# A change to a kernel

A Trainium2 kernel in raw Bass. Each change is traced through the code before it is run; then its result is given, and at the end why.

## The inputs

The reference program's inputs, by name, type and shape:

~~~text
x: float32 [16, 64, 256]
ctx_1024: float32 [16, 1601, 256]
L0_xattn_Wq: float32 [256, 1024]
L0_xattn_Wkv: float32 [256, 2048]
L0_xattn_Wo: float32 [1024, 256]
L0_xattn_ln_g: float32 [256]
L0_xattn_ln_b: float32 [256]
L0_attn_q_heads: float32 [256, 256]
L0_attn_k_heads: float32 [256, 256]
L0_attn_v_heads: float32 [256, 256]
L0_attn_output_proj: float32 [256, 256]
L0_ffn_Wgate: float32 [256, 8]
L0_ffn_bgate: float32 [8]
L0_ffn_W1: float32 [8, 256, 512]
L0_ffn_b1: float32 [8, 512]
L0_ffn_W2: float32 [8, 256, 512]
L0_ffn_b2: float32 [8, 512]
L0_ffn_Wg: float32 [8, 512, 512]
L0_ffn_bg: float32 [8, 512]
L0_ffn_Wl: float32 [8, 512, 512]
L0_ffn_bl: float32 [8, 512]
L0_ffn_W3: float32 [8, 512, 256]
L0_ffn_b3: float32 [8, 256]
~~~

## The kernel

This version passes the check below. Parts that the changes do not touch are left out, as marked.

~~~python
from contextlib import ExitStack
import concourse.bass as bass
from concourse import mybir
F32 = mybir.dt.float32
F32R = mybir.dt.float32r
U32 = mybir.dt.uint32
I32 = mybir.dt.int32
ALU = mybir.AluOpType
ACT = mybir.ActivationFunctionType
AX_X = mybir.AxisListType.X
P = 128
B, NQ, DIM = 16, 64, 256
NK = 1601
HEADS, DH = 16, 64
TOK = B * NQ
TT = TOK // P
DC = DIM // P
PAIRS = HEADS // 2
HALF = TOK // 2
UH = HEADS // 2
UQ = UH * NQ
UNITS = 2 * B
KT = -(-NK // P)
# ... lines 24 to 35 left out
    def __init__(self, nc, sb, ps, sem, tag, x, ident, halfpow, split, xn=None):
        self.nc, self.x, self.ident, self.halfpow, self.split = nc, x, ident, halfpow, split
# ... lines 38 to 42 left out
        self.hT = sb(f"{tag}_hT", [P, DC, TOK], F32)
# ... lines 44 to 52 left out
        self.turned = sem(f"{tag}_turned")
        self.copied = sem(f"{tag}_copied")
# ... lines 55 to 81 left out
    def scalar_copy(self, act):
        for th in range(2):
            for c in range(DC):
                act.wait_ge(self.turned, 2 * th + c + 1)
                act.activation(self.hT[:, c, th * HALF:(th + 1) * HALF], self.ps[:, 2 * th + c, :],
                               ACT.Copy).then_inc(self.copied, 1)
# ... lines 88 to 99 left out
def constants(nc, ident, ones, halfpow, res_x, x, zeroed, made, x_in):
    with nc.Block() as block:
# ... lines 102 to 111 left out
        def _(sp):
            tokens = x.rearrange("b q d -> (b q) d").rearrange("(i p) d -> p i d", p=P)
# ... lines 114 to 116 left out
    def sem(name):
        kept.append(ctx.enter_context(nc.semaphore(name)))
        return kept[-1]
# ... lines 120 to 130 left out
        self.rstd, self.shift = sb("rstd", [P, KT], F32), sb("shift", [P, KT], F32)
# ... lines 132 to 157 left out
def queries(nc, res_x, x_in, ident, halfpow, Wq, WkT, QT, ctx_in, turned_in, turned_last, cx, gain, bias, ln_g, ln_b,
            g_row, gb_in, turned0, spent):
    with ExitStack() as ctx:
        sb = lambda n, s, d: ctx.enter_context(nc.sbuf_tensor(n, s, d))
        sem = collecting(nc, ctx, spent)
        bank = ctx.enter_context(nc.psum_tensor("q_banks", [P, 8, HALF], F32))
        ln = LayerNorm(nc, sb, bank[:, 0:4, :], sem, "ln1", res_x, ident, halfpow, True)
# ... lines 165 to 181 left out
        q_made, q_copied, q_high, q_low = sem("q_made"), sem("q_copied"), sem("q_high"), sem("q_low")
        k_made, k_act, k_dve = sem("k_made"), sem("k_act"), sem("k_dve")
# ... lines 184 to 187 left out
        normed = sem("f_normed")
# ... lines 189 to 402 left out
def attend(nc, ident, halfpow, ctx_in, turned_in, turned_last, cx, QT, OT, Wv, Wo, weights_in, turned0, earlier, spent):
    with ExitStack() as ctx:
        sb = lambda n, s, d: ctx.enter_context(nc.sbuf_tensor(n, s, d))
        ps = lambda n, s: ctx.enter_context(nc.psum_tensor(n, s, F32))
        sem = collecting(nc, ctx, spent)
        raw, nrm, st, ve, negmu, rstd, shift = cx.raw, cx.nrm, cx.st, cx.ve, cx.negmu, cx.rstd, cx.shift
# ... lines 409 to 418 left out
        top = sb("top", [P, UQ], F32)
        top_col_s = sb("top_col_s", [P, 4], F32)
        turned, rnow = cx.turned, sb("rnow", [P, KT], F32)
# ... lines 422 to 434 left out
        scored, copied, maxed = sem("scored"), sem("copied"), sem("maxed")
        top_turned, top_col, top_spread = sem("top_turned"), sem("top_col"), sem("top_spread")
        shifted, expd, p_high, p_low = sem("shifted"), sem("expd"), sem("p_high"), sem("p_low")
# ... lines 438 to 450 left out
        with nc.Block() as block:
            @block.sync
            def _(sp):
                def step(k):
# ... lines 455 to 460 left out
                    if (f := k.unit(-9)):
                        r, u = f
                        wait(sp, q_low, unit(r, u))
                        for c in range(DC):
                            src = QT[u * PAIRS // 2:(u + 1) * PAIRS // 2, :, c, bass.ds(r, 1), :]
# ... lines 466 to 541 left out
            def _(act):
                def step(k):
# ... lines 544 to 548 left out
                    if (f := k.back(LAG - 2)):
                        r, u, t = f
                        n = rows(t)
                        act.wait_ge(expd, slot(r, u, t) + 1)
                        wait(act, multiplied, slot(r, u, t) - (RING - 2))
                        act.activation(ph[0:n, ring(t), :], s[0:n, u, t, :], ACT.Copy).then_inc(p_high, 1)
                    if (f := k.back(LAG - 3)):
                        r, u, t = f
                        n = rows(t)
                        act.wait_ge(shifted, slot(r, u, t) + 1)
                        act.activation(s[0:n, u, t, :], s[0:n, u, t, :], ACT.Exp, scale=SCALE).then_inc(expd, 1)
                    for n, t in later(k.context(at_norm)):
# ... lines 561 to 563 left out
                        act.activation(nrm[0:m, t, :], raw[0:m, t, :], ACT.Identity, bias=shift[0:m, t:t + 1],
                                       scale=rstd[0:m, t:t + 1]).then_inc(c_norm, 1)
                    if (f := k.back(0)):
                        r, u, t = f
                        n = rows(t)
                        act.wait_ge(scored, slot(r, u, t) + 1)
# ... lines 570 to 572 left out
                        act.activation(s[0:n, u, t, :], score[0:n, slot(0, u, t) % 2, :], ACT.Copy,
                                       scale=rnow[0:n, t:t + 1]).then_inc(copied, 1)
                    for n, t in k.context(at_high):
# ... lines 576 to 580 left out
                        wait(act, scored, slot(n - 1, 1, t) + 1)
                        m = rows(t)
                        act.activation(th[:, t, :, 0:m], turned[:, t, :, 0:m], ACT.Copy).then_inc(t_high, 1)
                    if (f := k.unit(KT + LAG)):
# ... lines 585 to 587 left out
                        act.activation(o[:, u], acc[:, u], ACT.Copy).then_inc(drained, 1)
                clock(act, step)
            @block.vector
            def _(v):
                def step(k):
                    if (f := k.unit(KT + 2)):
# ... lines 594 to 596 left out
                        v.tensor_reduce(top_col_s[:, :], misc[:, u], AX_X, ALU.max).then_inc(top_col, 1)
                    if (f := k.back(LAG - 4)):
# ... lines 599 to 602 left out
                        v.tensor_tensor(s[0:n, u, t, :], s[0:n, u, t, :], misc[0:n, u], ALU.subtract
                                        ).then_inc(shifted, 1)
# ... lines 605 to 610 left out
                    if (f := k.back(1)):
                        r, u, t = f
                        n = rows(t)
                        if t == 1:
                            wait(v, top_turned, unit(r, u))
                            v.wait_ge(copied, slot(r, u, t) + 1)
                            v.tensor_tensor(top[:, :], s[:, u, 0, :], s[:, u, 1, :], ALU.max).then_inc(maxed, 1)
                        elif t > 1:
                            v.wait_ge(copied, slot(r, u, t) + 1)
                            v.wait_ge(maxed, (KT - 1) * unit(r, u) + t - 1)
                            v.tensor_tensor(top[0:n, :], top[0:n, :], s[0:n, u, t, :], ALU.max).then_inc(maxed, 1)
                    if (f := k.unit(-5)):
                        r, u = f
                        v.wait_ge(q_in, 16 * DC * (unit(r, u) + 1))
                        wait(v, scored, KT * (unit(r, u) - 1))
# ... lines 626 to 654 left out
def project_out(nc, res_x, cx, gain, bias, ones, OT, IV, earlier, spent):
    with ExitStack() as ctx:
        sb = lambda n, s, d: ctx.enter_context(nc.sbuf_tensor(n, s, d))
        ps = lambda n, s: ctx.enter_context(nc.psum_tensor(n, s, F32))
        sem = collecting(nc, ctx, spent)
# ... lines 660 to 664 left out
        at = sb("at", [P, 3, DC, B // 2, 2 * NQ], F32)
# ... lines 666 to 677 left out
        sums_in, inverted, parts_out, parts_in = sem("sums_in"), sem("inverted"), sem("parts_out"), sem("parts_in")
# ... lines 679 to 684 left out
        v_made, v_high, v_low, out_made, added = (sem("v_made"), sem("v_high"), sem("v_low"), sem("out_made"),
                                                  sem("added"))
# ... lines 687 to 691 left out
        def side(w, g, hh):
            return w[:, :, group(g).start + hh:group(g).stop:2, hh * DH:(hh + 1) * DH]
        def plain(g, hh):
            return wv[:, :, group(g).start + hh:group(g).stop:2, :]
        with nc.Block() as block:
            @block.sync
            def _(sp):
                for p in range(PAIRS):
                    sp.dma_start(sums[p * B:(p + 1) * B, :], OT[p, 0, 0]).then_inc(sums_in, 16)
                for p in range(PAIRS):
                    if p == 1:
                        sp.wait_ge(inverted, 1)
# ... lines 704 to 706 left out
                        for hh in range(2):
                            sp.dma_start(ir[hh * PAIRS:(hh + 1) * PAIRS, :].rearrange("k (b t) -> k b t", t=NQ),
                                         IV[:, :, hh * NQ:(hh + 1) * NQ]).then_inc(parts_in, 16)
# ... lines 710 to 734 left out
            def _(pe):
# ... lines 736 to 745 left out
                def values(p):
                    if p == 0:
                        pe.wait_ge(folded, 2 * DC)
                        pe.wait_ge(bias_set, 1)
                    if p % (PAIRS // 2) == 0:
                        pe.wait_ge(wv_low, 2 * (p // (PAIRS // 2) + 1))
                    for t in range(2):
                        if p == 0 and t == 0:
                            pe.wait_ge(whose_made, 1)
                            pe.wait_ge(parts_low, 1)
                        if p >= 1:
                            pe.wait_ge(i_copied, 2 * (p - 1) + t + 1)
                        cols = slice(t * HALF, (t + 1) * HALF)
                        pe.matmul(pi[:, t, :], whose_r[:, p, :], irl[:, cols], start=True, stop=False)
                        pe.matmul(pi[:, t, :], whose_r[:, p, :], irh[:, cols], start=False, stop=True
                                  ).then_inc(i_made, 1)
                        if p >= 1:
                            pe.wait_ge(v_scaled, 2 * (p - 1) + t + 1)
                        pe.wait_ge(at_low, 2 * p + t + 1)
                        for hh in range(2):
                            for c in range(DC):
                                m = three_passes(pe, pv[:, t, :], wvh[:, c, 2 * p + hh, :], wvl[:, c, 2 * p + hh, :],
                                                 ath[:, p % 2, t, c, :, hh * NQ:(hh + 1) * NQ],
                                                 atl[:, p % 2, t, c, :, hh * NQ:(hh + 1) * NQ],
                                                 hh == 0 and c == 0, hh == 1 and c == DC - 1)
                        m.then_inc(v_made, 1)
                values(0)
                for p in range(PAIRS):
                    if p + 1 < PAIRS:
                        values(p + 1)
# ... lines 776 to 778 left out
                    for i in range(TT):
                        w = slice(i * P, (i + 1) * P)
                        m = three_passes(pe, po[:, i, :], vh[:, p % 2, w], vl[:, p % 2, w], woh[:, p, :], wol[:, p, :],
                                         p == 0 and i % 2 == 0, p == PAIRS - 1, skip_group_check=True)
# ... lines 783 to 787 left out
            def _(act):
                def high_at(p, t):
                    j = 2 * p + t
                    act.wait_ge(at_in[j % 3], 16 * (j // 3 + 1))
                    if p >= 2:
                        act.wait_ge(v_made, 2 * (p - 2) + t + 1)
                    act.activation(ath[:, p % 2, t], at[:, j % 3], ACT.Copy).then_inc(at_high, 1)
                def high_weights(g):
                    act.wait_ge(h_zero, g + 1)
                    for hh in range(2):
                        act.activation(side(wvh, g, hh), plain(g, hh), ACT.Copy).then_inc(wv_high, 1)
                act.wait_ge(folded, 2 * DC)
                act.wait_ge(bias_made, 2)
                act.activation(flat[0:1, 0, :], po[0:1, 0:4, :], ACT.Copy).then_inc(bias_set, 1)
# ... lines 802 to 806 left out
                act.activation(irh[:, :], ir[:, :], ACT.Copy).then_inc(parts_high, 1)
                high_at(1, 0)
                for p in range(PAIRS):
                    for t in range(2):
                        act.wait_ge(i_made, 2 * p + t + 1)
                        wait(act, v_scaled, 2 * p + t)
                        act.activation(iv[:, :], pi[:, t, :], ACT.Copy).then_inc(i_copied, 1)
# ... lines 814 to 816 left out
                        act.activation(vh[:, p % 2, t * HALF:(t + 1) * HALF], vu[:, :], ACT.Copy
# ... lines 818 to 820 left out
                        if p == 0 and t == 1:
                            act.activation(woh[:, :, :], wo[:, :, :], ACT.Copy).then_inc(wo_high, 1)
# ... lines 823 to 829 left out
            def _(v):
                def low_at(p, t):
                    v.wait_ge(at_high, 2 * p + t + 1)
                    v.tensor_tensor(atl[:, p % 2, t], at[:, (2 * p + t) % 3], ath[:, p % 2, t].bitcast(F32),
                                    ALU.subtract).then_inc(at_low, 1)
                def low_weights(g):
                    v.wait_ge(l_zero, g + 1)
                    for hh in range(2):
                        v.wait_ge(wv_high, 2 * g + hh + 1)
                        v.tensor_tensor(side(wvl, g, hh), plain(g, hh), side(wvh, g, hh).bitcast(F32), ALU.subtract
# ... lines 840 to 842 left out
                for c in range(DC):
                    for n in range(2):
                        cols = slice(n * HALF, (n + 1) * HALF)
                        v.wait_ge(first_made, n + 1)
                        v.scalar_tensor_tensor(out=flat[:, c, cols], in0=flat[:, c, cols], scalar=gain[:, c:c + 1],
                                               in1=pv[:, n, :], op0=ALU.mult, op1=ALU.subtract).then_inc(folded, 1)
                v.wait_ge(sums_in, 16 * PAIRS)
                v.reciprocal(parts_of_one[:, :], sums[:, :]).then_inc(inverted, 1)
# ... lines 851 to 856 left out
                v.memset(wvl[:, :, group(1), :].bitcast(F32), 0.0).then_inc(l_zero, 1)
                for p in range(PAIRS):
                    for t in range(2):
                        cols = slice(t * HALF, (t + 1) * HALF)
                        v.wait_ge(i_copied, 2 * p + t + 1)
                        v.wait_ge(v_made, 2 * p + t + 1)
                        wait(v, v_low, 2 * p + t)
                        v.tensor_tensor(vu[:, :], pv[:, t, :], iv[:, :], ALU.mult).then_inc(v_scaled, 1)
                        v.wait_ge(v_high, 2 * p + t + 1)
                        v.tensor_tensor(vl[:, p % 2, cols], vu[:, :], vh[:, p % 2, cols].bitcast(F32),
                                        ALU.subtract).then_inc(v_low, 1)
                        if p == 0 and t == 0:
                            low_at(1, 1)
                        if p == 0 and t == 1:
                            low_at(2, 0)
                            low_at(2, 1)
                        if 0 < p < PAIRS - 2:
                            low_at(p + 2, t)
                    if p == 1:
                        low_weights(1)
                for i in range(TT):
                    v.wait_ge(out_made, (i | 1) + 1)
                    v.tensor_tensor(res_x[:, i, :], res_x[:, i, :], po[:, i, :], ALU.add).then_inc(added, 1)
# ... lines 880 to 885 stand in the diff
        sem = lambda n: ctx.enter_context(nc.semaphore(n))
        bank = ctx.enter_context(nc.psum_tensor("s_banks", [P, 8, HALF], F32))
        ln = LayerNorm(nc, sb, bank[:, 0:4, :], sem, "ln2", res_x, ident, halfpow, False)
# ... lines 889 to 900 stand in the diff
        inv = sb("s_inv", [P, 2, SH], F32)
        aT = sb("s_aT", [P, 2, SPAIRS, P], F32)
# ... lines 903 to 916 stand in the diff
                sp.dma_start(w[:, :, :, :], Wqkv.rearrange("n (c p) d -> p n c d", p=P)).then_inc(w_in, 16)
                sp.dma_start(wo[:, :, :], WoT.rearrange("(c p) d -> p c d", p=P)).then_inc(wo_in, 16)
                sp.wait_ge(nil_set, 1)
                flat = XG.rearrange("(p n) d -> p (n d)", p=P)
                w4 = ROWS // P * DIM // 4
                for n in range(4):
                    sp.dma_start(flat[:, n * w4:(n + 1) * w4], nil[:, :]).then_inc(cleared, 16)
# ... lines 924 to 1006 stand in the diff
                            pr = 4 * g + n
                            mm = pe.transpose(bank[:, 4 + g, n * P:(n + 1) * P],
                                              s[:, i % 4, 2 * pr:2 * pr + 2, :].rearrange("p h k -> p (h k)"), ident[:, :])
                        mm.then_inc(turned, 1)
                def outputs(i):
# ... lines 1012 to 1023 stand in the diff
                    if i >= 1:
                        pe.wait_ge(added, i)
                    for c in range(DC):
# ... lines 1027 to 1066 stand in the diff
                        if i >= 2:
# ... lines 1068 to 1106 stand in the diff
                    if i >= 2:
                        v.wait_ge(inverted, i - 1)
                        v.wait_ge(normed, i - 1)
# ... lines 1110 to 1133 stand in the diff
TOP = 2
MT = 256
TILES = (TOP * TOK + E * (MT - 1)) // MT
ROWS = TILES * MT
BIASES = 4 * FC
def route(nc, res_x, ident, ones, halfpow, Wgate, bgate, xn, share, comb, place, placef, spots, owner, earlier):
    with ExitStack() as ctx:
        sb = lambda n, s, d: ctx.enter_context(nc.sbuf_tensor(n, s, d))
        ps = lambda n, s: ctx.enter_context(nc.psum_tensor(n, s, F32))
        sem = lambda n: ctx.enter_context(nc.semaphore(n))
        bank = ps("r_banks", [P, 4, HALF])
        ln = LayerNorm(nc, sb, bank, sem, "ln3", res_x, ident, halfpow, False, xn)
        wg = sb("r_wg", [P, DC, E], F32)
        bg = sb("r_bg", [E, 1], F32)
        logitsT = sb("r_logitsT", [E, TOK], F32)
        before = sb("r_before", [P, P], F32)
        iota_e = sb("r_iota_e", [P, E], F32)
        iota_t = sb("r_iota_t", [P, TILES], F32)
        logits = sb("r_logits", [P, TT, E], F32)
        best = sb("r_best", [P, TT, 8], F32)
        which = sb("r_which", [P, TT, 8], U32)
        whichf = sb("r_whichf", [P, TT, TOP], F32)
        gap = sb("r_gap", [P, TT], F32)
        egap = sb("r_egap", [P, TT], F32)
        den = sb("r_den", [P, TT], F32)
        hot = sb("r_hot", [P, TOP, TT, E], F32)
        both = sb("r_both", [P, TT, E], F32)
# ... lines 1161 to 1165 left out
        base = sb("r_base", [P, E], F32)
# ... lines 1167 to 1171 left out
        pr = ps("r_pr", [P, TT + 1, E])
        w_in, g1, g2 = sem("r_w_in"), sem("r_g1"), sem("r_g2")
# ... lines 1174 to 1176 left out
        steps = ["max", "index", "indexf", "gap", "den", "share0", "share1", "hot", "both", "sofar", "mixed", "comb",
                 "over", "tiles1", "tiles", "end1", "end2", "ends", "base", "spot", "picked", "placef", "place",
# ... lines 1179 to 1181 left out
        at, n = {}, 0
        for name in steps:
            n += counts.get(name, 1)
            at[name] = n
        with nc.Block() as block:
# ... lines 1187 to 1191 left out
            def _(pool):
                pool.memset(before[:, :], 1.0).then_inc(g1, 1)
                pool.memset(sofar[:, 0, :], 0.0).then_inc(g2, 1)
                pool.iota(iota_e[:, :], [[1, E]], base=0, channel_multiplier=0,
                          allow_small_or_imprecise_dtypes=True).then_inc(g2, 1)
                pool.iota(spots[:, :], [[1, MT]], base=0, channel_multiplier=0,
                          allow_small_or_imprecise_dtypes=True).then_inc(g2, 1)
                pool.iota(iota_t[:, :], [[1, TILES]], base=0, channel_multiplier=0,
                          allow_small_or_imprecise_dtypes=True).then_inc(g2, 1)
                pool.wait_ge(g1, 1)
                pool.affine_select(out=before[:, :], in_=before[:, :], compare_op=ALU.is_gt, fill=0.0, base=0,
                                   pattern=[[1, P]], channel_multiplier=-1).then_inc(g2, 1)
                ln.pool_root(pool)
                clear(pool, earlier)
            @block.tensor
            def _(pe):
                ln.tensor_turn(pe)
                pe.wait_ge(w_in, 32)
                for t in range(2):
                    pe.wait_ge(ln.copied, 2 * t + 2)
                    for c in range(DC):
                        m = pe.matmul(bank[0:E, 2 * t, :], wg[:, c, :], ln.hT[:, c, t * HALF:(t + 1) * HALF],
                                      start=c == 0, stop=c == DC - 1)
                    m.then_inc(gatedT, 1)
                for i in range(TT):
                    pe.wait_ge(gT_copied, i // 4 + 1)
                    m = pe.transpose(pg[:, i, :], logitsT[:, i * P:(i + 1) * P], ident[0:E, 0:E])
                m.then_inc(gated, 1)
                pe.wait_ge(d, at["sofar"])
                pe.wait_ge(g2, 5)
                pe.matmul(pr[:, 0:TT, :], ones[:, :], sofar[:, 0:TT, :], start=True, stop=False)
                pe.matmul(pr[:, 0:TT, :], before[:, :], both[:, :, :], start=False, stop=True)
                pe.matmul(pr[:, TT, :], ones[:, :], sofar[:, TT, :], start=True, stop=True).then_inc(ranked, 1)
            @block.scalar
            def _(act):
                ln.scalar_copy(act)
                act.wait_ge(w_in, 32)
                for t in range(2):
                    act.wait_ge(gatedT, t + 1)
                    act.activation(logitsT[:, t * HALF:(t + 1) * HALF], bank[0:E, 2 * t, :], ACT.Identity,
                                   bias=bg[:, 0:1]).then_inc(gT_copied, 1)
                act.wait_ge(gated, 1)
                act.activation(logits[:, :, :], pg[:, :, :], ACT.Copy).then_inc(g_copied, 1)
                act.wait_ge(d, at["gap"])
                act.activation(egap[:, :], gap[:, :], ACT.Exp).then_inc(edone, 1)
                act.wait_ge(ranked, 1)
                act.activation(rank[:, :, :], pr[:, :, :], ACT.Copy).then_inc(r_copied, 1)
            @block.vector
            def _(v):
                done = [0]
                def after(name):
                    v.wait_ge(d, at[name])
# ... lines 1244 to 1246 left out
                ln.vector_normalise(v)
# ... lines 1248 to 1257 left out
                inc(v.tensor_scalar(den[:, :], egap[:, :], 1.0, None, ALU.add))
# ... lines 1259 to 1261 left out
                inc(v.tensor_tensor(share[:, 1, :], egap[:, :], share[:, 0, :], ALU.mult))
                v.wait_ge(g2, 5)
                for k in range(TOP):
                    inc(v.tensor_tensor(hot[:, k], whichf[:, :, k].unsqueeze(2).broadcast_to([P, TT, E]),
# ... lines 1266 to 1268 left out
                for i in range(TT):
                    v.wait_ge(d, at["both"] + i)
# ... lines 1271 to 1310 left out
def experts(nc, res_x, ident, W1, W2, Wg, Wl, W3, Bias, b3, XG, YG, xn, share, comb, place, placef, spots, owner, out):
    with ExitStack() as ctx:
        sb = lambda n, s, d: ctx.enter_context(nc.sbuf_tensor(n, s, d))
        ps = lambda n, s: ctx.enter_context(nc.psum_tensor(n, s, F32))
        sem = lambda n: ctx.enter_context(nc.semaphore(n))
# ... lines 1316 to 1341 left out
        py = ps("py", [P, MT // P, DIM])
# ... lines 1343 to 1349 left out
        turned, x_high, x_low = sem("e_turned"), sem("e_x_high"), sem("e_x_low")
# ... lines 1351 to 1355 left out
        y_made, y_copied = sem("e_y_made"), sem("e_y_copied")
# ... lines 1357 to 1376 left out
        with nc.Block() as block:
            @block.sync
            def _(sp):
                def expert(i):
                    return sp.value_load(owner[0:1, bass.ds(i, 1)], min_val=0, max_val=E - 1)
                def tile_rows(i, b):
                    if isinstance(i, int) and i == 1:
                        sp.wait_ge(sent, 16 * TT * TOP)
                    wait(sp, turned, i - 1)
# ... lines 1386 to 1395 left out
                def weights(i, n, e):
                    wait(sp, w_low[n], i)
                    ws, rows_, width = [((W1, W2), DC, F), ((Wg,), FC, F), ((Wl,), FC, F), ((W3,), FC, DIM)][n]
                    at = parts[n].start
# ... lines 1400 to 1441 left out
            def _(pe):
                def first(i, b, h):
# ... lines 1444 to 1450 left out
                    m.then_inc(turned, 1)
# ... lines 1452 to 1660 left out
        sem = lambda n: ctx.enter_context(nc.semaphore(n))
# ... lines 1662 to 1718 left out
def layer(nc, x, ctx_in, turned_in, turned_last, g_row, Wq, WkT, Wv, Wo, ln_g, ln_b, Wqkv, WoT, Wgate, bgate, W1, W2, Wg, Wl, W3, Bias, b3, out):
    scratch = lambda n, s: nc.dram_tensor(n, s, F32, kind="Internal").ap()
    QT = scratch("queries_scratch", (PAIRS, P, DC, B, 2 * NQ))
# ... lines 1722 to 1725 left out
    with ExitStack() as ctx:
        sb = lambda n, s, d: ctx.enter_context(nc.sbuf_tensor(n, s, d))
        sem = lambda n: ctx.enter_context(nc.semaphore(n))
        ident, ones, halfpow = sb("ident", [P, P], F32), sb("ones", [P, P], F32), sb("halfpow", [P, 16], F32)
        res_x = sb("res_x", [P, TT, DIM], F32)
# ... lines 1731 to 1736 left out
        with ExitStack() as rows_ctx:
            cx = Context(lambda n, s, d: rows_ctx.enter_context(nc.sbuf_tensor(n, s, d)))
# ... lines 1739 to 1741 left out
            with nc.sbuf_tensor("turned", [P, KT, DC, P], F32) as cx.turned:
# ... lines 1743 to 1753 left out
def kernel(x, ctx_1024, L0_xattn_Wq, L0_xattn_Wkv, L0_xattn_Wo, L0_xattn_ln_g, L0_xattn_ln_b, L0_attn_q_heads,
# ... lines 1755 to 1761 left out
    turned = ctx_1024.transpose(0, 2, 1).reshape(B, DC, P, NK)
# ... lines 1763 to 1786 left out
~~~

## The check

Each version is built for the chip and then run in the instruction-level simulator with its race detector on. The run must end, and the outputs must be finite and agree with the reference within bounds. A version can fail by a data race, a semaphore race, a deadlock, NaN or inf, wrong values, a read of memory that it has not written, or a refusal by the build. The simulator fills memory that was never written with NaN and refuses most reads of bytes that still belong to an earlier tile. The race detector takes semaphore waits and drains, with what follows from them, as order. Queue order serves between TensorE's matmuls and transposes, except in the row-tile case below; on another engine it does not order a compute instruction's write after an earlier compute instruction's read, whatever the distance. It also counts as data races, when nothing orders them, two engines on one PSUM bank and 32-partition quadrant, reads included; two matmuls from different row tiles of one tiling mode into one bank and quadrant; and two Pool instructions in which different Q7 cores both read or both write the same 16 partitions, the cores being counted from each operand's start partition. A wait on an engine's compute instruction covers its earlier compute instructions. Most reads of SBUF or PSUM bytes last written under another tensor's name are refused, padding included.

## Change 1, to the kernel above

~~~diff
--- before.py
+++ after.py
@@ -880,6 +880,7 @@
                 v.wait_ge(added, TT)
 SH, SD = 16, 16
 SPAIRS = SH // 2
+SG = 4
 def self_attention(nc, res_x, ident, halfpow, Wqkv, WoT, XG):
     with ExitStack() as ctx:
         sb = lambda n, s, d: ctx.enter_context(nc.sbuf_tensor(n, s, d))
@@ -889,12 +890,11 @@
         w = sb("w_qkv", [P, 3, DC, DIM], F32)
         wo = sb("w_so", [P, DC, DIM], F32)
         qT = sb("s_qT", [P, DC, TOK], F32)
-        kT = sb("s_kT", [P, DC, TOK], F32)
         vb = sb("s_vb", [P, B, SPAIRS, 2 * SD], F32)
-        mine = sb("s_mine", [P, 8], F32)
-        above = sb("s_above", [P, NQ], F32)
-        above2 = sb("s_above2", [P, NQ], F32)
-        kb = sb("s_kb", [P, 16, 8, NQ], F32)
+        mine8, mine = sb("s_mine8", [P, 2 * SG], F32), sb("s_mine", [P, SG], F32)
+        above, above2 = sb("s_above", [P, NQ], F32), sb("s_above2", [P, NQ], F32)
+        above_r, ident_r = sb("s_above_r", [P, 2 * SG, NQ], F32R), sb("s_ident_r", [P, P], F32R)
+        kb = sb("s_kb", [P, DC, B, SG, NQ], F32)
         s = sb("s_s", [P, 4, SH, NQ], F32)
         top = sb("s_top", [P, 2, SH], F32)
         tot = sb("s_tot", [P, 2, SH], F32)
@@ -903,14 +903,15 @@
         oT = sb("s_oT", [P, 2, DC, P], F32)
         nil = sb("s_nil", [P, ROWS // P * DIM // 4], F32)
         w_in, wo_in, nil_set, cleared = sem("s_w_in"), sem("s_wo_in"), sem("s_nil_set"), sem("s_cleared")
-        g1, g2, v_zero = sem("s_g1"), sem("s_g2"), sem("s_v_zero")
-        qk_made, qk_copied, v_made = sem("s_qk_made"), sem("s_qk_copied"), sem("s_v_made")
-        v_laid = sem("s_v_laid")
-        k_laid0, k_laid, scored, masked = sem("s_k_laid0"), sem("s_k_laid"), sem("s_scored"), sem("s_masked")
-        topped, shifted, expd, summed, inverted, normed = (sem("s_topped"), sem("s_shifted"), sem("s_expd"),
-                                                           sem("s_summed"), sem("s_inverted"), sem("s_normed"))
+        g1, g2, g3, cast, v_zero = sem("s_g1"), sem("s_g2"), sem("s_g3"), sem("s_cast"), sem("s_v_zero")
+        q_made, q_copied, k_made, k_laid = sem("s_q_made"), sem("s_q_copied"), sem("s_k_made"), sem("s_k_laid")
+        k_laid0, v_made, v_laid = sem("s_k_laid0"), sem("s_v_made"), sem("s_v_laid")
+        scored, topped, shifted, expd, summed, inverted, normed = (
+            sem("s_scored"), sem("s_topped"), sem("s_shifted"), sem("s_expd"), sem("s_summed"), sem("s_inverted"),
+            sem("s_normed"))
         turned, a_copied, o_made, o_copied, y_made, added = (sem("s_turned"), sem("s_a_copied"), sem("s_o_made"),
                                                              sem("s_o_copied"), sem("s_y_made"), sem("s_added"))
+        side = lambda r: slice(r * NQ, (r + 1) * NQ)
         with nc.Block() as block:
             @block.sync
             def _(sp):
@@ -924,83 +925,87 @@
                 sp.wait_ge(cleared, 64)
             @block.gpsimd
             def _(pool):
-                pool.memset(nil[:, :], 0.0).then_inc(nil_set, 1)
-                pool.memset(mine[:, :], 1.0).then_inc(g1, 1)
+                pool.memset(mine8[:, :], 1.0).then_inc(g1, 1)
                 pool.memset(above[:, :], 0.0).then_inc(g1, 1)
                 pool.memset(above2[:, :], 0.0).then_inc(g1, 1)
-                pool.memset(vb[:, :, :, :], 0.0).then_inc(v_zero, 1)
                 pool.wait_ge(g1, 3)
-                pool.affine_select(out=mine[:, :], in_=mine[:, :], compare_op=ALU.is_ge, fill=0.0, base=0,
+                pool.affine_select(out=mine8[:, :], in_=mine8[:, :], compare_op=ALU.is_ge, fill=0.0, base=0,
                                    pattern=[[-SD, 8]], channel_multiplier=1).then_inc(g2, 1)
                 pool.affine_select(out=above[:, :], in_=above[:, :], compare_op=ALU.is_ge, fill=-1e30, base=0,
                                    pattern=[[-1, NQ]], channel_multiplier=1).then_inc(g2, 1)
                 pool.affine_select(out=above2[:, :], in_=above2[:, :], compare_op=ALU.is_ge, fill=-1e30, base=-NQ,
                                    pattern=[[-1, NQ]], channel_multiplier=1).then_inc(g2, 1)
                 pool.wait_ge(g2, 3)
-                pool.affine_select(out=mine[:, :], in_=mine[:, :], compare_op=ALU.is_ge, fill=0.0, base=SD - 1,
+                pool.affine_select(out=mine8[:, :], in_=mine8[:, :], compare_op=ALU.is_ge, fill=0.0, base=SD - 1,
                                    pattern=[[SD, 8]], channel_multiplier=-1).then_inc(g2, 1)
+                pool.wait_ge(g2, 4)
+                pool.tensor_tensor(mine[:, :], mine8[:, 0:SG], mine8[:, SG:2 * SG], ALU.add).then_inc(g3, 1)
                 ln.pool_root(pool)
-                pool.wait_ge(g2, 4)
-                def lay_keys(i):
-                    pool.wait_ge(qk_copied, 4 if i < TT // 2 else 8)
-                    for n in range(1, 4):
-                        g = 4 * i + n
-                        b, m = 2 * i + n // 2, n % 2
-                        if g >= 16:
-                            pool.wait_ge(scored, g - 15)
-                        keys = kT[:, m, b * NQ:(b + 1) * NQ].unsqueeze(1).broadcast_to([P, 8, NQ])
-                        pool.tensor_tensor(kb[:, g % 16, :, :], keys, mine[:, :].unsqueeze(2).broadcast_to([P, 8, NQ]),
-                                           ALU.mult).then_inc(k_laid, 1)
-                def normalise(i):
+                pool.memset(nil[:, :], 0.0).then_inc(nil_set, 1)
+                pool.memset(vb[:, :, :, :], 0.0).then_inc(v_zero, 1)
+                for i in range(TT):
                     pool.wait_ge(inverted, i + 1)
                     pool.tensor_tensor(s[:, i % 4], s[:, i % 4], inv[:, i % 2, :].unsqueeze(2).broadcast_to([P, SH, NQ]),
                                        ALU.mult).then_inc(normed, 1)
-                for i in range(3):
-                    lay_keys(i)
-                for i in range(TT):
-                    normalise(i)
-                    if i + 3 < TT:
-                        lay_keys(i + 3)
             @block.tensor
             def _(pe):
                 ln.tensor_turn(pe)
                 pe.wait_ge(w_in, 16)
-                for n in range(8):
-                    t, kind, m = n // 4, n // 2 % 2, n % 2
+                def queries_keys(t):
                     pe.wait_ge(ln.copied, 2 * t + 2)
-                    bk = 4 + n % 4
-                    if n >= 4:
-                        pe.wait_ge(qk_copied, n - 3)
-                    for c in range(DC):
-                        mm = pe.matmul(bank[:, bk, :], w[:, kind, c, m * P:(m + 1) * P],
-                                       ln.hT[:, c, t * HALF:(t + 1) * HALF], start=c == 0, stop=c == DC - 1)
-                    mm.then_inc(qk_made, 1)
-                def values(b):
-                    if b >= 4:
-                        pe.wait_ge(v_laid, 2 * (b - 3))
+                    for m in range(DC):
+                        for kind in range(2):
+                            if t > 0 and kind == 0:
+                                pe.wait_ge(q_copied, m + 1)
+                            if t > 0 and kind == 1:
+                                pe.wait_ge(k_laid if m else k_laid0, SG if m else 1)
+                            for c in range(DC):
+                                mm = pe.matmul(bank[:, 4 + 2 * m + kind, :], w[:, kind, c, m * P:(m + 1) * P],
+                                               ln.hT[:, c, t * HALF:(t + 1) * HALF], start=c == 0, stop=c == DC - 1)
+                            mm.then_inc(k_made if kind else q_made, 1)
+                def values(i):
+                    if i < 4:
+                        m, kind = i // 2, i % 2
+                        if kind == 0:
+                            pe.wait_ge(q_copied, DC + m + 1)
+                        else:
+                            pe.wait_ge(k_laid if m else k_laid0, 2 * SG if m else 2)
                     else:
-                        pe.wait_ge(qk_copied, b + 5)
-                    for hh in range(2):
+                        pe.wait_ge(v_laid, 2 * (i - 3))
+                    for b2 in range(2):
+                        tokens = side(2 * i + b2)
                         for c in range(DC):
-                            heads = w[:, 2, c, :].rearrange("p (j e d) -> p j e d", e=2, d=SD)[:, :, hh, :]
-                            mm = pe.matmul(bank[hh * NQ:(hh + 1) * NQ, 4 + b % 4, 0:P], ln.hT[:, c, b * NQ:(b + 1) * NQ],
-                                           heads, start=c == 0, stop=c == DC - 1)
+                            for hh in range(2):
+                                heads = w[:, 2, c, :].rearrange("p (j e d) -> p j e d", e=2, d=SD)[:, :, hh, :]
+                                mm = pe.matmul(bank[side(hh), 4 + i % 4, b2 * P:(b2 + 1) * P], ln.hT[:, c, tokens],
+                                               heads, start=c == 0, stop=c == DC - 1)
                     mm.then_inc(v_made, 1)
                 def scores(i):
-                    for n in range(4):
-                        b2, m = n // 2, n % 2
-                        if n == 0:
-                            pe.wait_ge(k_laid0, i + 1)
-                        else:
-                            pe.wait_ge(k_laid, 3 * i + n)
-                        if i >= 2 and n == 0:
-                            pe.wait_ge(masked, 2 * (i - 1))
-                        b = 2 * i + b2
-                        pe.matmul(bank[b2 * NQ:(b2 + 1) * NQ, 2 * (i % 2) + m, :], qT[:, m, b * NQ:(b + 1) * NQ],
-                                  kb[:, (4 * i + n) % 16, :, :], start=True, stop=True).then_inc(scored, 1)
+                    if i in (0, TT // 2):
+                        t = i // (TT // 2)
+                        pe.wait_ge(q_copied, DC * (t + 1))
+                        pe.wait_ge(k_laid0, t + 1)
+                        pe.wait_ge(k_laid, SG * (t + 1))
+                    if i == 0:
+                        pe.wait_ge(cast, 3)
+                        pe.wait_ge(ln.copied, 4)
+                    if i >= 2:
+                        pe.wait_ge(shifted, i - 1)
+                    for r in range(2):
+                        pe.matmul(bank[:, 2 * (i % 2) + r, :], ident_r[:, :], above_r[:, :, :], start=True, stop=True)
+                    for m in range(DC):
+                        for b2 in range(2):
+                            b = 2 * i + b2
+                            for r in range(2):
+                                mm = pe.matmul(bank[side(b2), 2 * (i % 2) + r, m * SG * NQ:(m + 1) * SG * NQ],
+                                               qT[side(r), m, side(b)], kb[side(r), m, b, :, :],
+                                               start=False, stop=True, skip_group_check=True)
+                    mm.then_inc(scored, 1)
                 def turn(i):
                     pe.wait_ge(normed, i + 1)
-                    if i >= 1:
+                    if i == 0:
+                        pe.wait_ge(v_laid, 2 * TT)
+                    else:
                         pe.wait_ge(a_copied, 2 * i)
                     for g in range(2):
                         for n in range(4):
@@ -1012,12 +1017,13 @@
                     pe.wait_ge(a_copied, 2 * i + 2)
                     if i >= 1:
                         pe.wait_ge(o_copied, i)
-                    for pr in range(SPAIRS):
-                        m, r = pr // 4, 32 * (pr % 4)
+                    for m in range(DC):
                         for b2 in range(2):
-                            mm = pe.matmul(bank[r:r + 32, 6, m * P + b2 * NQ:m * P + (b2 + 1) * NQ],
-                                           vb[:, 2 * i + b2, pr, :], aT[:, i % 2, pr, b2 * NQ:(b2 + 1) * NQ],
-                                           start=True, stop=True)
+                            for at in range(4):
+                                mm = pe.matmul(bank[32 * at:32 * at + 32, 6, m * P + b2 * NQ:m * P + (b2 + 1) * NQ],
+                                               vb[:, 2 * i + b2, 4 * m + at, :],
+                                               aT[:, i % 2, 4 * (at // 2) + 2 * m + at % 2, b2 * NQ:(b2 + 1) * NQ],
+                                               start=True, stop=True)
                     mm.then_inc(o_made, 1)
                 def project(i):
                     pe.wait_ge(o_copied, i + 1)
@@ -1027,40 +1033,56 @@
                         mm = pe.matmul(bank[:, 7, 0:DIM], oT[:, i % 2, c, :], wo[:, c, :], start=c == 0,
                                        stop=c == DC - 1)
                     mm.then_inc(y_made, 1)
-                for i in range(3):
-                    for b in (range(4), range(4, 10), range(10, B))[i]:
-                        values(b)
-                    scores(i)
-                pe.wait_ge(v_laid, 2 * B)
+                queries_keys(0)
+                scores(0)
+                queries_keys(1)
+                scores(1)
+                for i in range(TT):
+                    values(i)
                 pe.wait_ge(wo_in, 16)
                 for i in range(TT):
+                    if i + 2 < TT:
+                        scores(i + 2)
                     turn(i)
                     if i >= 1:
                         project(i - 1)
-                    if i + 3 < TT:
-                        scores(i + 3)
                     outputs(i)
                 project(TT - 1)
             @block.scalar
             def _(act):
-                ln.scalar_copy(act)
-                for n in range(8):
-                    t, kind, m = n // 4, n // 2 % 2, n % 2
-                    act.wait_ge(qk_made, n + 1)
-                    act.activation((kT if kind else qT)[:, m, t * HALF:(t + 1) * HALF], bank[:, 4 + n % 4, :],
-                                   ACT.Copy).then_inc(qk_copied, 1)
-                act.wait_ge(v_zero, 1)
-                for b in range(B):
-                    act.wait_ge(v_made, b + 1)
-                    for hh in range(2):
-                        r = slice(hh * NQ, (hh + 1) * NQ)
-                        src = bank[r, 4 + b % 4, 0:P].rearrange("p (j d) -> p j d", d=SD)
-                        act.activation(vb[r, b, :, hh * SD:(hh + 1) * SD], src, ACT.Copy).then_inc(v_laid, 1)
+                def lay(t):
+                    for m in range(DC):
+                        act.wait_ge(q_made, DC * t + m + 1)
+                        act.activation(qT[:, m, t * HALF:(t + 1) * HALF], bank[:, 4 + 2 * m, :], ACT.Copy
+                                       ).then_inc(q_copied, 1)
+                    act.wait_ge(k_made, DC * t + DC)
+                    if t == 0:
+                        act.wait_ge(g3, 1)
+                    for f in range(SG):
+                        act.activation(kb[:, 1, t * B // 2:(t + 1) * B // 2, f, :],
+                                       bank[:, 7, :].rearrange("p (b k) -> p b k", k=NQ), ACT.Copy,
+                                       scale=mine[:, f:f + 1]).then_inc(k_laid, 1)
                 def exp(i):
                     act.wait_ge(shifted, i + 1)
                     act.activation(s[:, i % 4], s[:, i % 4], ACT.Exp, scale=SD ** -0.5).then_inc(expd, 1)
+                act.wait_ge(g2, 4)
+                for r, a in enumerate((above, above2)):
+                    act.activation(above_r[side(r), :, :], a[side(r), :].unsqueeze(1).broadcast_to([NQ, 2 * SG, NQ]),
+                                   ACT.Copy).then_inc(cast, 1)
+                act.activation(ident_r[:, :], ident[:, :], ACT.Copy).then_inc(cast, 1)
+                ln.scalar_copy(act)
+                lay(0)
+                lay(1)
                 exp(0)
-                exp(1)
+                act.wait_ge(v_zero, 1)
+                for i in range(TT):
+                    act.wait_ge(v_made, i + 1)
+                    for hh in range(2):
+                        src = bank[side(hh), 4 + i % 4, 0:2 * P].rearrange("p (b j d) -> p b j d", b=2, d=SD)
+                        act.activation(vb[side(hh), 2 * i:2 * i + 2, :, hh * SD:(hh + 1) * SD], src, ACT.Copy
+                                       ).then_inc(v_laid, 1)
+                    if i == 3:
+                        exp(1)
                 for i in range(TT):
                     for g in range(2):
                         act.wait_ge(turned, 2 * i + g + 1)
@@ -1068,39 +1090,33 @@
                             act.wait_ge(o_made, i - 1)
                         act.activation(aT[:, i % 2, 4 * g:4 * g + 4, :], bank[:, 4 + g, :], ACT.Copy
                                        ).then_inc(a_copied, 1)
+                    if i + 2 < TT:
+                        exp(i + 2)
                     act.wait_ge(o_made, i + 1)
                     if i >= 2:
                         act.wait_ge(y_made, i - 1)
                     act.activation(oT[:, i % 2], bank[:, 6, 0:DC * P], ACT.Copy).then_inc(o_copied, 1)
-                    if i + 2 < TT:
-                        exp(i + 2)
             @block.vector
             def _(v):
                 ln.vector_normalise(v)
-                v.wait_ge(g2, 4)
-                v.tensor_copy(above[NQ:P, :], above2[NQ:P, :]).then_inc(g1, 1)
-                v.wait_ge(g1, 4)
-                def lay_keys(i):
-                    v.wait_ge(qk_copied, 4 if i < TT // 2 else 8)
-                    g, b = 4 * i, 2 * i
-                    if g >= 16:
-                        v.wait_ge(scored, g - 15)
-                    keys = kT[:, 0, b * NQ:(b + 1) * NQ].unsqueeze(1).broadcast_to([P, 8, NQ])
-                    v.tensor_tensor(kb[:, g % 16, :, :], keys, mine[:, :].unsqueeze(2).broadcast_to([P, 8, NQ]),
+                v.wait_ge(g3, 1)
+                def lay_keys(t):
+                    v.wait_ge(k_made, DC * t + 1)
+                    keys = bank[:, 5, :].rearrange("p (b k) -> p b k", k=NQ)
+                    v.tensor_tensor(kb[:, 0, t * B // 2:(t + 1) * B // 2, :, :],
+                                    keys.unsqueeze(2).broadcast_to([P, B // 2, SG, NQ]),
+                                    mine[:, :].unsqueeze(1).unsqueeze(3).broadcast_to([P, B // 2, SG, NQ]),
                                     ALU.mult).then_inc(k_laid0, 1)
                 def shift(i):
-                    for m in range(2):
-                        v.wait_ge(scored, 4 * i + 3 + m)
-                        if i >= 4:
-                            v.wait_ge(turned, 2 * (i - 3))
-                        v.tensor_tensor(s[:, i % 4, 8 * m:8 * m + 8, :], bank[:, 2 * (i % 2) + m, :],
-                                        above[:, :].unsqueeze(1).broadcast_to([P, 8, NQ]), ALU.add).then_inc(masked, 1)
-                    v.wait_ge(masked, 2 * i + 2)
+                    both = bank[:, 2 * (i % 2):2 * (i % 2) + 2, :].rearrange("p r (h k) -> p (r h) k", k=NQ)
+                    v.wait_ge(scored, i + 1)
                     if i >= 2:
                         v.wait_ge(shifted, i - 1)
-                    v.tensor_reduce(top[:, i % 2], s[:, i % 4], AX_X, ALU.max).then_inc(topped, 1)
+                    v.tensor_reduce(top[:, i % 2], both, AX_X, ALU.max).then_inc(topped, 1)
                     v.wait_ge(topped, i + 1)
-                    v.tensor_tensor(s[:, i % 4], s[:, i % 4], top[:, i % 2].unsqueeze(2).broadcast_to([P, SH, NQ]),
+                    if i >= 4:
+                        v.wait_ge(turned, 2 * (i - 3))
+                    v.tensor_tensor(s[:, i % 4], both, top[:, i % 2].unsqueeze(2).broadcast_to([P, SH, NQ]),
                                     ALU.subtract).then_inc(shifted, 1)
                 def invert(i):
                     v.wait_ge(expd, i + 1)
@@ -1110,24 +1126,21 @@
                     v.tensor_reduce(tot[:, i % 2], s[:, i % 4], AX_X, ALU.add).then_inc(summed, 1)
                     v.wait_ge(summed, i + 1)
                     v.reciprocal(inv[:, i % 2], tot[:, i % 2]).then_inc(inverted, 1)
-                for i in range(4):
-                    lay_keys(i)
+                def add(i):
+                    v.wait_ge(y_made, i + 1)
+                    v.tensor_tensor(res_x[:, i, :], res_x[:, i, :], bank[:, 7, 0:DIM], ALU.add).then_inc(added, 1)
+                lay_keys(0)
                 shift(0)
+                lay_keys(1)
                 shift(1)
-                for i in range(-1, TT):
-                    if 0 <= i < TT - 4:
-                        lay_keys(i + 4)
-                    if i + 1 < TT:
-                        invert(i + 1)
-                    if i >= 1:
-                        v.wait_ge(y_made, i)
-                        v.tensor_tensor(res_x[:, i - 1, :], res_x[:, i - 1, :], bank[:, 7, 0:DIM], ALU.add
-                                        ).then_inc(added, 1)
-                    if i + 3 < TT:
-                        shift(i + 3)
-                v.wait_ge(y_made, TT)
-                v.tensor_tensor(res_x[:, TT - 1, :], res_x[:, TT - 1, :], bank[:, 7, 0:DIM], ALU.add
-                                ).then_inc(added, 1)
+                for i in range(TT):
+                    invert(i)
+                    if i + 2 < TT:
+                        shift(i + 2)
+                    if i >= 2:
+                        add(i - 2)
+                add(TT - 2)
+                add(TT - 1)
                 v.wait_ge(added, TT)
 E, F = 8, 512
 FC = F // P
~~~

### Trace

1. Hunks in order.
- Header: `SG = 4`.
- Buffers: `kT` goes; `mine8` [P,8], `mine` [P,4], `above_r` and `ident_r` (F32R) come; `kb` becomes [P,DC,B,SG,NQ].
- Semaphores: `masked`, `qk_*` go; `g3`, `cast`, `q_*`, `k_made` come.
- Pool: builds `mine`, later fills `nil` and `vb`, and only normalises.
- TensorE: projections split into `queries_keys(t)`, banks 4..7; `values(i)` takes two batches per bank; `scores` puts the mask into PSUM and accumulates; `outputs` reindexes `aT`.
- ScalarE: casts, `lay`, wider value copies, `exp` moved.
- VectorE: `lay_keys(t)`, `shift` straight from PSUM, `add` two trips behind.

2. Space. Old `kb` is 16·8·64·4 = 32768 bytes per partition; the new one is 2·16·4·64·4 = 32768. `kT` frees 8192, and the two F32R tiles add 2048 + 512. The total falls.

3. Masks on Pool. `g1` reaches 3, then three selects take `g2` to 3, then the second `mine8` select takes it to 4. `pool.wait_ge(g2, 4)` stands before the add, so both halves of `mine8` are final. `mine[p,f]` is 1 where (p // 16) % 4 == f. ScalarE's `act.wait_ge(g2, 4)` covers `above` and `above2`. Pool reaches 4 without waiting on another engine, so placing that wait before `ln.scalar_copy` cannot close a cycle.

4. Does the head order survive? In `scores`, side r holds heads 8m+4r+f, and `kb` keeps only rows with (p // 16) % 4 == f. Output goes to bank r, columns (4m+f)·64, so `s` slot is 8r+4m+f. A pair in `aT` is 4r+2m+f//2, and the real pair is 4m+2r+f//2. `outputs` uses V pair 4m+at with `4 * (at // 2) + 2 * m + at % 2`; at = 2r+f//2 gives exactly 4r+2m+f//2. The reindexing is right.

5. Accumulation. The mask matmul is [128,128] by [128,512] with `start=True`: it writes all 512 columns of one bank on four quadrants and sets every bit. Eight score matmuls follow with `start=False`, so each adds. The Trainium skill's PSUM page states that a matmul without `first_mm` adds where the bit is set. The identity in F32R passes 0 and roughly -1e30, all finite; `above_r` rows 0..63 come from `above`, 64..127 from `above2`, matching the query partition b2·64+q.

6. Row tiles. Score matmuls with r=0 and r=1 use rows 0..63 and 64..127. Could they meet in one bank and quadrant? The target is `2 * (i % 2) + r`, so r=0 always goes to the even bank and r=1 to the odd one. The preceding mask matmul spans the whole array, a different tiling mode that overlaps both row tiles, and is earlier in TensorE's order. Operand starts agree: `qT[side(r)...]` and `kb[side(r)...]` are both at 64r.

7. Banks 0..3 were the normalisation's. `scores(0)` waits `ln.copied` 4, after ScalarE copied all four. `scores(1)` follows on the same queue. For i>=2, `pe.wait_ge(shifted, i - 1)` means `shift(i-2)` finished both reads of that bank pair.

8. Banks 4..7. `queries_keys(0)` makes q0 in 4, k0 in 5, q1 in 6, k1 in 7. For t=1: bank 4 waits `q_copied` 1, bank 5 `k_laid0` 1, bank 6 `q_copied` 2, bank 7 `k_laid` 4 (four scaled copies). `values(0..3)` wait `q_copied` 3, `k_laid0` 2, `q_copied` 4, `k_laid` 8. `values(4)` waits `v_laid` 2, `values(7)` 8. Each is exactly the last reader of that bank.

9. Values groups. Within a b2, hh 0 and 1 interleave over c, but on different quadrants. The `start=True` of b2=1 clears bits of the completed b2=0 group only; data remains. The copy reads 256 columns as (b=2, j=8, d=16), matching two 128-column halves. `act.wait_ge(v_zero, 1)` orders the memset of `vb` before.

10. Operands. VectorE `lay_keys` uses [P,8,4,64], three free dims; `low_weights` already runs `tensor_tensor` with three free dims that do not merge. One PSUM input, one SBUF input. `shift` likewise has one PSUM input; `both` merges because the banks lie 512 apart and heads 64 apart. Copy with a per-partition scale appears with `rnow`. `mine` is covered by `g3` on both engines.

11. Start-up order as a deadlock check. TensorE: keys 0, scores 0 (needs `cast` 3, `q_copied` 2, `k_laid0` 1, `k_laid` 4), keys 1, scores 1, values. ScalarE: casts, `scalar_copy`, `lay(0)`, `lay(1)`, `exp(0)`. VectorE: `lay_keys(0)`, `shift(0)`, `lay_keys(1)`, `shift(1)`. `lay(1)` needs `q_made` 3, after scores 0, which needs `lay(0)` and `lay_keys(0)`, not `lay(1)`. `lay_keys(1)` needs `k_made` 3, which needs `k_laid0` 1. `exp(1)` after the fourth value copy needs `shifted` 2, and scores 1 precede the values. No cycle.

12. Steady loop, i=2. TensorE: scores 4 (needs `shifted` 3, `q_copied` 4, `k_laid0` 2, `k_laid` 8), turn 2 (`normed` 3), project 1 (`added` 1), outputs 2. VectorE: invert 2, shift 4 (`scored` 5, `turned` 2), add 0 (`y_made` 1, from TensorE trip 1). ScalarE: aT 2, `exp(4)` (`shifted` 5), then oT. Scores 4 precede project 1, so add 0 is reached. Last trip: project 6 waits `added` 6, given by add 5, which needs `y_made` 6 from trip 6; project 7 waits `added` 7 from add 6. It drains.

13. Reuse of `s`: shift 4 overwrites slot 0 after `turned` 2, which is turn 0; that follows `normed` 1, `inverted` 1 and `expd` 1. `top[:, i % 2]` is rewritten after `shifted` i-1, which is its last reader. `turn(0)` waits `v_laid` 16 = 2·TT, covering all ScalarE reads of banks 4..7 and all writes of `vb`. Later turns wait `a_copied` 2i.

14. Removed waits: `masked` guarded the score banks and is replaced by `shifted`; the ring waits on `scored` for `kb` vanish because `kb` now has a place for every batch. Parts of `LayerNorm` and the head of `invert` are left out or unchanged.

15. Weighing: no fault was found. The riskiest new access is the row-tiled accumulation onto the masked banks; `2 * (i % 2) + r` keeps row tiles apart, and the full-bank `start=True` sets the bits. The forecast is a pass, the remaining doubt being a builder rule about mixed groups or the two added semaphores.

Verdict before the run: it passes the check (chance of passing: 84 in 100).

### Result

The version passed the check. It also gave the right result on a Trainium2 chip.

## Why change 1 passed

A near version failed with a data race:

~~~text
RaceCondition: Serialization hazard (Pool instruction with Q7 core 4 reading SBUF partitions 64-79 then Pool instruction with Q7 core 0 reading SBUF partitions 64-79): the earlier instruction is Pool instruction #64 and engine Pool is only synchronized with Pool instructions through #63 when the current instruction issues; two Q7 cores both reading, or both writing, the same 16 SBUF partitions at the same time can corrupt data and hang the Pool engine (seen on trn2 hardware). Make the Pool engine wait for the earlier instruction's completion before it issues the current one.
Earlier instruction:
[cut]
~~~

From that version to this one (the hunks that bear on the fault; 5 others are left out):

~~~diff
--- before.py
+++ after.py
@@ -939,8 +939,4 @@
                 pool.affine_select(out=mine8[:, :], in_=mine8[:, :], compare_op=ALU.is_ge, fill=0.0, base=SD - 1,
                                    pattern=[[SD, 8]], channel_multiplier=-1).then_inc(g2, 1)
-                for r, a in enumerate((above, above2)):
-                    pool.tensor_copy(above_r[side(r), :, :],
-                                     a[side(r), :].unsqueeze(1).broadcast_to([NQ, 2 * SG, NQ])).then_inc(g3, 1)
-                pool.tensor_copy(ident_r[:, :], ident[:, :]).then_inc(g3, 1)
                 pool.wait_ge(g2, 4)
                 pool.tensor_tensor(mine[:, :], mine8[:, 0:SG], mine8[:, SG:2 * SG], ALU.add).then_inc(g3, 1)
@@ -992,10 +988,10 @@
                         pe.wait_ge(k_laid, SG * (t + 1))
                     if i == 0:
-                        pe.wait_ge(g3, 4)
+                        pe.wait_ge(cast, 3)
                         pe.wait_ge(ln.copied, 4)
                     if i >= 2:
                         pe.wait_ge(shifted, i - 1)
                     for r in range(2):
-                        pe.matmul(bank[:, 2 * (i % 2) + r, :], ident_r[:, :], above_r[:, :, :], start=True, stop=False)
+                        pe.matmul(bank[:, 2 * (i % 2) + r, :], ident_r[:, :], above_r[:, :, :], start=True, stop=True)
                     for m in range(DC):
                         for b2 in range(2):
@@ -1071,4 +1066,9 @@
                     act.wait_ge(shifted, i + 1)
                     act.activation(s[:, i % 4], s[:, i % 4], ACT.Exp, scale=SD ** -0.5).then_inc(expd, 1)
+                act.wait_ge(g2, 4)
+                for r, a in enumerate((above, above2)):
+                    act.activation(above_r[side(r), :, :], a[side(r), :].unsqueeze(1).broadcast_to([NQ, 2 * SG, NQ]),
+                                   ACT.Copy).then_inc(cast, 1)
+                act.activation(ident_r[:, :], ident[:, :], ACT.Copy).then_inc(cast, 1)
                 ln.scalar_copy(act)
                 lay(0)
~~~

The easiest place to break was building the two-sided mask: its lower half lies on partitions 64 to 127, so the operand starts at 64. The rule, from the message, is that two Q7 cores must not both read (or both write) the same 16 partitions in unsynchronised Pool instructions. Cores are counted from the operand's start, a settled fact here.

In the near version Pool ran `pool.tensor_copy(above_r[side(r), :, :], ...)`. For r = 1 the read of `above2` starts at 64, so core 0 reads 64-79. The second select on `mine8` starts at 0 over 128 partitions, so its core 4 reads the same 64-79. The copies stood before `pool.wait_ge(g2, 4)`; the last wait passed, `pool.wait_ge(g2, 3)`, covers only the first three selects. That matches a Pool synchronised through #63 with #64 open; #64 is likely that select.

Here the copies are ScalarE instructions, `act.activation(above_r[side(r), :, :], ...)`, behind `act.wait_ge(g2, 4)`. Every printed Pool operand in this block starts at partition 0, so each core keeps its own partitions. TensorE then waits `pe.wait_ge(cast, 3)`: two mask copies and the identity. The body of `ln.pool_root` is not printed.

The trace in hindsight. The forecast was right. Step 3 came closest: it shows `act.wait_ge(g2, 4)` covering `above` and `above2`, and that this wait cannot close a cycle. It tested `mine8` ordering, but no step counted Q7 cores from operand starts, so the risk that broke the near version was left unexamined; step 15 named the row-tiled accumulation as riskiest instead. Recounted: `kb` is 32768 bytes before and after, `v_laid` ends at 16, `values(0..3)` wait 3, 2, 4, 8, and add 5 needs `y_made` 6. The result settles step 15's doubts on mixed groups and on the net two extra semaphores. Step 14 leaves unprinted lines aside and claims nothing from them.

To carry over. When a change puts half-height operands such as partitions 64 to 127 on Pool, count the Q7 cores from each operand's start partition and check for a completion wait against neighbouring full-height Pool instructions. Moving such copies to ScalarE removes that hazard, provided the consumers wait on the new engine's semaphore.
